# A change to a kernel

A Trainium2 kernel in raw Bass. Each change is traced through the code before it is run; then its result is given, and at the end why.

## The inputs

The reference program's inputs, by name, type and shape:

~~~text
x: float32 [32, 56, 128]
ctx_1024: float32 [32, 1500, 128]
L0_xattn_gamma: float32 [128]
L0_xattn_beta: float32 [128]
L1_xattn_Wqkv: float32 [128, 384]
L1_xattn_bqkv: float32 [384]
L1_xattn_Wos: float32 [128, 128]
L1_xattn_bos: float32 [128]
L1_xattn_Wq: float32 [128, 128]
L1_xattn_bq: float32 [128]
L1_xattn_Wkv: float32 [128, 256]
L1_xattn_bkv: float32 [256]
L1_xattn_Woc: float32 [128, 128]
L1_xattn_boc: float32 [128]
L1_xattn_W1: float32 [128, 512]
L1_xattn_b1: float32 [512]
L1_xattn_W2: float32 [512, 128]
L1_xattn_b2: float32 [128]
L2_xattn_Wq: float32 [128, 128]
L2_xattn_bq: float32 [128]
L2_xattn_Wk: float32 [128, 128]
L2_xattn_bk: float32 [128]
L2_xattn_Wv: float32 [128, 128]
L2_xattn_bv: float32 [128]
L2_xattn_W1: float32 [128, 128]
L2_xattn_b1: float32 [128]
L2_xattn_W2: float32 [128, 128]
L2_xattn_b2: float32 [128]
L2_xattn_W3: float32 [128, 128]
L2_xattn_b3: float32 [128]
L2_xattn_gamma: float32 [1]
L3_xattn_ln1_g: float32 [128]
L3_xattn_ln1_b: float32 [128]
L3_xattn_ln2_g: float32 [128]
L3_xattn_ln2_b: float32 [128]
L3_xattn_ln3_g: float32 [128]
L3_xattn_ln3_b: float32 [128]
L3_xattn_a1_wq: float32 [128, 128]
L3_xattn_a1_wk: float32 [128, 128]
L3_xattn_a1_wv: float32 [128, 128]
L3_xattn_a1_wo: float32 [128, 128]
L3_xattn_a1_bo: float32 [128]
L3_xattn_a2_wq: float32 [128, 128]
L3_xattn_a2_wk: float32 [128, 128]
L3_xattn_a2_wv: float32 [128, 128]
L3_xattn_a2_wo: float32 [128, 128]
L3_xattn_a2_bo: float32 [128]
L3_xattn_ff_w1: float32 [128, 1024]
L3_xattn_ff_b1: float32 [1024]
L3_xattn_ff_w2: float32 [512, 128]
L3_xattn_ff_b2: float32 [128]
L3_xattn_d_q1: float32 [1]
L3_xattn_d_k1: float32 [1]
L3_xattn_d_v1: float32 [1]
L3_xattn_d_w1: float32 [1]
L3_xattn_d_q2: float32 [1]
L3_xattn_d_k2: float32 [1]
L3_xattn_d_v2: float32 [1]
L3_xattn_d_w2: float32 [1]
~~~

## The kernel

This version passes the check below. Parts that the changes do not touch are left out, as marked.

~~~python
from contextlib import ExitStack
import concourse.bass as bass
from concourse import mybir
ALU = mybir.AluOpType
ACT = mybir.ActivationFunctionType
AX = mybir.AxisListType
F32 = mybir.dt.float32
F16 = mybir.dt.float16
BF16 = mybir.dt.bfloat16
B, NQ, NK, D = 32, 56, 1500, 128
H, DH = 16, 8
TOK = B * NQ
CH = 448
NCH = TOK // CH
KP, NJ = 125, 12
HQ = H * NQ
NT = HQ // 128
BANK = 512
HID = 4 * D
NF = HID // D
ROUND = 12582912.0
HALF_ROUND = 1024.0
SCALE = DH ** -0.5
# ... lines 24 to 28 left out
def tokens(n):
    return bass.ds(n * NQ, NQ)
def transfers(n, buffer, each=1, buffers=2):
    return (n - buffer) * (16 * each // buffers) + 16 * each
def wait_apart(engine, semaphore, value, beat):
    engine.wait_ge(semaphore, value)
    engine.sem_inc(beat, 1)
def sweep(engine, step, lag, buffers=2, aside=None, total=B):
    for n in range(4):
        step(n, n % buffers, lambda k, n=n: k <= n)
    if aside:
        aside()
    with engine.Fori(4 // buffers, total // buffers) as i:
        for r in range(buffers):
            step(i * buffers + r, r, lambda k: k >= 0)
    for n in range(total, total + lag):
        step(n, n % buffers, lambda k, n=n: n - k < total)
class Mem:
    pass
def memory(nc, ctx, tag):
    def sb(name, shape, dt=F32):
        return ctx.enter_context(nc.sbuf_tensor(tag + name, shape, dt))
    def ps(name, shape, dt=F32):
        return ctx.enter_context(nc.psum_tensor(tag + name, shape, dt))
# ... lines 53 to 107 left out
def load_phase(nc, m, w):
    with ExitStack() as ctx:
        sb, ps, sem = memory(nc, ctx, "load_")
# ... lines 111 to 115 left out
        first, turned, copied, clipped, exped, small = (
            sem(s) for s in ("first", "turned", "copied", "clipped", "exped", "small"))
# ... lines 118 to 170 left out
        sb, ps, sem = memory(nc, ctx, "l0_")
# ... lines 172 to 191 left out
                def step(n, r, live):
                    if live(4):
                        sp.wait_ge(turned, 3 * (n - 3))
                        sp.wait_ge(kv_done, n - 3)
                        sp.wait_ge(phi_ready, n - 3)
                    else:
                        sp.wait_ge(ones_set, 4)
                    rows = ctx_in[bass.ds(n, 1)].rearrange("o (p j) d -> (o p) j d", j=NJ)
                    for a, b in CN_PARTS:
                        sp.dma_start(cn[r][a:b, :, 0:D], rows[a:b]).then_inc(ctx_loaded[r], 16)
# ... lines 202 to 210 left out
                def step(n, p, live):
                    pool.wait_ge(turned_copied, 3 * n + 3)
                    pool.dma_start(ctx_turned[bass.ds(n, 1)].rearrange("o d k -> (o d) k"), ct[p][:, :]
                                   ).then_inc(ctx_stored[p], 16)
# ... lines 215 to 283 left out
                def step(n, p, live):
                    if live(4):
                        act.wait_ge(ratio_done, n - 3)
                        act.activation(den[p][:, :], ndp[:, p, NQ:2 * NQ], ACT.Identity, bias=m.eps6[:, 0:1]
                                       ).then_inc(den_shifted, 1)
                    if live(0):
                        act.wait_ge(clipped, n + 1)
                        act.activation(neg[p][:, :, :], neg[p][:, :, :], ACT.Exp).then_inc(exped, 1)
                        if live(2):
                            act.wait_ge(ctx_stored[p], transfers(n - 2, p))
                        for k in range(3):
                            act.wait_ge(turned, 3 * n + k + 1)
                            act.activation(ct[p][:, 500 * k:500 * k + 500], tp[:, k, 0:500], ACT.Copy
                                           ).then_inc(turned_copied, 1)
                sweep(act, step, 4)
class Norm:
    def __init__(self, sb, sem, tag, x, out, eps, gain=None, bias=None):
        self.x, self.out, self.eps, self.gain, self.bias = x, out, eps, gain, bias
# ... lines 302 to 309 left out
def norm_pe(pe, m, nm, bank, x_ready):
# ... lines 311 to 313 left out
    for c in range(NCH):
        pe.wait_ge(nm.squared, c + 1)
        pe.matmul(bank[32 * c:32 * c + 32, 4, 0:CH], m.mean[:, 0:32], nm.square[:, cols(c)], start=True, stop=True,
                  tile_position=(0, 32 * c)).then_inc(nm.var_ready, 1)
# ... lines 318 to 349 left out
def tokens_l0_l1(nc, m, w):
    with ExitStack() as ctx:
        sb, ps, sem = memory(nc, ctx, "t0_")
# ... lines 353 to 356 left out
        q_done, k_done, q_out, k_out = (sem(s) for s in ("q_done", "k_done", "q_out", "k_out"))
# ... lines 358 to 396 left out
def self_attention(nc, m, quantised):
    dt = BF16 if quantised else F32
    wv = m.a1wv[:, :] if quantised else m.wqkv[:, 2 * D:3 * D]
    with ExitStack() as ctx:
        sb, ps, sem = memory(nc, ctx, "s3_" if quantised else "s1_")
# ... lines 402 to 426 left out
        beat = sem("beat")
        with nc.Block() as block:
            @block.gpsimd
            def _(pool):
                def step(n, p, live):
                    if live(2):
                        pool.wait_ge(s_done, n - 1)
                    pool.tensor_tensor(qb[p][:, :].rearrange("p (h q) -> p h q", h=H),
                                       (m.qi if quantised else m.q)[:, tokens(n)].rearrange("p (o q) -> p o q", o=1)
                                       .to_broadcast([128, H, NQ]),
                                       m.mask_head[:, :].rearrange("p (h o) -> p h o", o=1)
                                       .to_broadcast([128, H, NQ]), ALU.mult).then_inc(q_spread, 1)
                sweep(pool, step, 0)
            @block.tensor
            def _(pe):
                def step(n, p, live):
# ... lines 443 to 459 left out
                    if live(2):
# ... lines 461 to 464 left out
                        for g in range(4):
                            last = pe.matmul(op[32 * g:32 * g + 32, p, 0:4 * NQ], vs[p][:, 32 * g:32 * g + 32],
                                             pt[p][:, 4 * NQ * g:4 * NQ * (g + 1)], start=True, stop=True,
                                             tile_position=(0, 32 * g))
# ... lines 469 to 476 left out
            def _(act):
                def step(n, p, live):
                    if live(0):
# ... lines 480 to 482 left out
                        if quantised:
# ... lines 484 to 486 left out
                            act.activation(e[p][:, :, :].rearrange("p t q -> p (t q)"), sp_[:, p, 0:NT * NQ], ACT.Exp,
                                           scale=m.alpha[:, 0:1]).then_inc(exped, 1)
# ... lines 489 to 499 left out
                    if live(0):
                        act.wait_ge(v_done, n + 1)
                        if quantised:
                            if live(1):
                                act.wait_ge(v_clipped, n)
                            act.activation(vr[:, :], vp[0:NQ, 0:D], ACT.Identity, bias=m.round[0:NQ, 0:1],
                                           scale=m.rdelta[0:NQ, 2:3]).then_inc(v_rounded, 1)
# ... lines 507 to 510 left out
                sweep(act, step, 1)
            @block.vector
            def _(dve):
                def spread(a):
                    return a[:, :].rearrange("p (t o) -> p t o", o=1).to_broadcast([128, NT, NQ])
                def shift(n, p, live):
# ... lines 517 to 519 left out
                    dve.tensor_reduce(top[:, :], sp_[:, p, 0:NT * NQ].rearrange("p (t q) -> p t q", t=NT),
                                      AX.X, ALU.max, negate=True).then_inc(top_ready, 1)
                    dve.wait_ge(top_ready, n + 1)
                    if live(1):
                        dve.wait_ge(exped, n)
                    dve.tensor_tensor(shifted[:, :, :], sp_[:, p, 0:NT * NQ].rearrange("p (t q) -> p t q", t=NT),
                                      spread(top), ALU.add).then_inc(s_shifted, 1)
                def copy_turned(n, p, live):
# ... lines 528 to 530 left out
                    dve.tensor_scalar(pt[1 - p][:, :], tp[0:NQ, 0, 0:HQ], 255.0, None, ALU.min).then_inc(p_copied, 1)
                def mask(n, p, live):
# ... lines 533 to 535 left out
                    dve.tensor_tensor(masked[:, :, :], op[:, p, 0:4 * NQ].rearrange("p (h q) -> p h q", h=4),
                                      m.mask_quad[:, :].rearrange("p (h o) -> p h o", o=1)
                                      .to_broadcast([128, 4, NQ]), ALU.mult).then_inc(o_masked, 1)
                def gather(n):
                    dve.wait_ge(o_masked, n - 1)
                    dve.reduce_sum(m.att[:, tokens(n - 2)], masked[:, :, :].rearrange("p h q -> p q h"), axis=AX.X
                                   ).then_inc(o_out, 1)
                def sums(n, p, live):
                    dve.wait_ge(exped, n + 1)
# ... lines 545 to 550 left out
                def step(n, p, live):
# ... lines 552 to 555 left out
                    if live(0) and quantised:
                        dve.wait_ge(summed, n + 1)
                        dve.tensor_scalar(total[:, :], total[:, :], m.delta[:, 3:4], None, ALU.mult
# ... lines 559 to 565 left out
                    if live(0) and quantised:
# ... lines 567 to 569 left out
                        dve.tensor_tensor(pn[:, :, :], e[p][:, :, :], spread(inv), ALU.mult).then_inc(weighed, 1)
                        dve.wait_ge(weighed, n + 1)
                        dve.tensor_scalar(pr[p][:, :, :], pn[:, :, :], ROUND, ROUND, ALU.add, ALU.subtract
                                          ).then_inc(p_ready, 1)
                    if not quantised:
# ... lines 575 to 582 left out
                        if live(0):
# ... lines 584 to 587 left out
                            dve.tensor_tensor(pr[p][:, :, :], e[p][:, :, :], spread(inv), ALU.mult).then_inc(p_ready, 1)
                    if live(0) and quantised:
# ... lines 590 to 592 left out
                        dve.tensor_scalar(vc[:, :], vr[:, :], ROUND, 127.0, ALU.subtract, ALU.min
# ... lines 594 to 598 left out
                sweep(dve, step, 2)
def tokens_l1_cross(nc, m):
    with ExitStack() as ctx:
        sb, ps, sem = memory(nc, ctx, "t1_")
# ... lines 603 to 607 left out
        with nc.Block() as block:
            @block.vector
            def _(dve):
                dve.reduce_sum(m.l2bs[:, :], m.l2b[:, :], axis=AX.X).then_inc(small, 1)
                dve.reciprocal(m.rdelta[:, :], m.delta[:, :]).then_inc(small, 1)
                for a in range(2):
                    d = lambda k: m.delta[:, 4 * a + k:4 * a + k + 1]
                    dve.tensor_scalar(m.alpha[:, a:a + 1], d(0), d(1), SCALE, ALU.mult, ALU.mult).then_inc(small, 1)
                    dve.tensor_scalar(m.oscale[:, a:a + 1], d(2), d(3), None, ALU.mult).then_inc(small, 1)
                for c in range(NCH):
                    dve.tensor_scalar(m.att[:, cols(c)], m.att[:, cols(c)], m.bqkv[:, 2:3], None, ALU.add
                                      ).then_inc(biased, 1)
                for c in range(NCH):
                    dve.wait_ge(o_done, c + 1)
                    dve.scalar_tensor_tensor(out=m.x[:, cols(c)], in0=bank[:, 4 + c, 0:CH], scalar=m.bos[:, 0:1],
                                             in1=m.x[:, cols(c)], op0=ALU.add, op1=ALU.add).then_inc(x_ready, 1)
                dve.wait_ge(x_ready, NCH)
                norm_dve(dve, m, n2, bank)
                for g in range(4):
                    for c in range(NCH):
                        i = g * NCH + c
                        dve.wait_ge(qs_high, i + 1)
                        dve.scalar_tensor_tensor(out=m.qst[32:64, g, cols(c)], in0=bank[32:64, 4 + i % 4, 0:CH],
                                                 scalar=m.bqs[32:64, g:g + 1], in1=m.qst[32:64, g, cols(c)],
                                                 op0=ALU.add, op1=ALU.subtract).then_inc(qs_low, 1)
            @block.scalar
            def _(act):
                norm_act(act, m, n2, bank)
                for c in range(NCH):
                    act.wait_ge(qh_done, c + 1)
                    act.activation(m.qh[:, cols(c)], bank[:, c, 0:CH], ACT.Identity, bias=m.bq[:, 0:1]
                                   ).then_inc(qh_out, 1)
                for g in range(4):
                    for c in range(NCH):
                        i = g * NCH + c
                        act.wait_ge(qs_done, i + 1)
                        act.activation(m.qst[:, g, cols(c)], bank[0:96, 4 + i % 4, 0:CH], ACT.Identity,
                                       bias=m.bqs[:, g:g + 1]).then_inc(qs_high, 1)
# ... lines 646 to 651 left out
                norm_pe(pe, m, n2, bank, x_ready)
                for c in range(NCH):
                    pe.wait_ge(n2.normed, c + 1)
                    pe.matmul(bank[:, c, 0:CH], m.wq[:, :], m.h[:, cols(c)], start=True, stop=True
                              ).then_inc(qh_done, 1)
                for g in range(4):
                    for c in range(NCH):
                        i = g * NCH + c
                        if i >= 4:
                            pe.wait_ge(qs_low, i - 3)
                        pe.matmul(bank[0:96, 4 + i % 4, 0:CH], m.wqs[:, g, :], m.h[:, cols(c)], start=True, stop=True
                                  ).then_inc(qs_done, 1)
def cross_attention(nc, m, ctx_turned):
    with ExitStack() as ctx:
# ... lines 666 to 678 stand in the diff
        stp = ps("stp", [128, 4, BANK])
        mxp = ps("mxp", [128, 2, BANK])
# ... lines 681 to 694 stand in the diff
        with nc.Block() as block:
            @block.sync
            def _(sp):
                sp.wait_ge(set_once, SETS)
                def load(n, p):
                    sp.dma_start(ct[p][:, :], ctx_turned[bass.ds(n, 1)].rearrange("o d k -> (o d) k")
                                 ).then_inc(ctx_loaded[p], 16)
                def step(n, p, live):
                    if live(0) and live(2):
                        sp.wait_ge(v_done, 3 * n - 3)
                    if live(0):
                        load(n, p)
                    if live(1):
                        r = 1 - p
                        if live(3):
                            wait_apart(sp, scored, NJ * (n - 2), beat)
                        sp.wait_ge(k_high, 3 * n)
                        for t in range(2):
                            for g in range(4):
                                sp.dma_start(ks[r][32 * t:32 * t + 32, g, 0:NK], kh[r][32 * g:32 * g + 32, 0:NK]
                                             ).then_inc(stacked[r], 16)
                        sp.wait_ge(k_low, 3 * n)
                        for g in range(4):
                            sp.dma_start(ks[r][64:96, g, 0:NK], kl[r][32 * g:32 * g + 32, 0:NK]
                                         ).then_inc(stacked[r], 16)
                sweep(sp, step, 1)
            @block.gpsimd
            def _(pool):
                for p in range(2):
                    pool.memset(ks[p][0:96, :, NK:W], 0.0).then_inc(set_once, 1)
# ... lines 725 to 748 stand in the diff
                pe.wait_ge(ones_set, 2)
                def project_k(n, p, k, live):
                    if k == 0:
# ... lines 752 to 771 stand in the diff
                                         m.wkv[:, D:2 * D], start=True, stop=True)
                    last.then_inc(v_done, 1)
                def piece(a, p, s, first):
                    if s == 0:
                        pe.wait_ge(k_high, 3 * a + 3)
                        pe.wait_ge(qh_spread, a + 1)
                    if s >= 2 or not first:
                        pe.wait_ge(piece_max, PIECES * a + s - 1)
                    pe.matmul(mxp[:, (PIECES * p + s) % 2, 0:500], qh[p][:, 128 * (s // 3):128 * (s // 3) + 128],
                              kh[p][:, 500 * (s % 3):500 * (s % 3) + 500], start=True, stop=True
                              ).then_inc(piece_done, 1)
                def score(a, p, j, first):
                    if j == 0:
                        pe.wait_ge(stacked[p], transfers(a, p, 12))
                        pe.wait_ge(qs_spread, a + 1)
                        pe.wait_ge(shift_laid, a + 1)
                    if j >= 2 or not first:
                        pe.wait_ge(exped, NJ * a + j - 1)
                    for g in range(4):
                        last = pe.matmul(stp[:, 2 * (j % 2) + g // 2, 224 * (g % 2):224 * (g % 2) + 224],
# ... lines 792 to 844 stand in the diff
                            if k == 0 and live(3):
                                act.wait_ge(weighed, NJ * (n - 2))
                            v = pp[0:KP, 0:512].rearrange("p (j c) -> p j c", j=4)
                            act.activation(vx[r][:, 4 * k:4 * k + 4, 0:4, 0:24],
                                           v[:, :, 0:96].rearrange("p j (g c) -> p j g c", g=4), ACT.Copy)
# ... lines 850 to 864 stand in the diff
                    dve.memset(ks[p][96:96 + NT, :, :], 1.0).then_inc(ones_set, 1)
                def gather(a, live3):
                    dve.wait_ge(weighed, NJ * (a + 1))
                    if live3:
                        dve.wait_ge(o_out, a)
                    dve.tensor_tensor(masked[:, :, :], pvp[:, 0:3 * NQ].rearrange("p (h q) -> p h q", h=3),
                                      m.mask_triple[:, :].rearrange("p (h o) -> p h o", o=1)
                                      .to_broadcast([128, 3, NQ]), ALU.mult).then_inc(o_masked, 1)
                    dve.tensor_copy(m.rb[:, tokens(a)], pvp[:, 3 * NQ:4 * NQ]).then_inc(o_masked, 1)
                    dve.wait_ge(o_masked, 2 * a + 1)
                    dve.reduce_sum(m.ra[:, tokens(a)], masked[:, :, :].rearrange("p h q -> p q h"), axis=AX.X
                                   ).then_inc(o_out, 1)
                def piece(a, p, s, first):
                    dve.wait_ge(piece_done, PIECES * a + s + 1)
                    if s == 0 and not first:
                        dve.wait_ge(top_ready, a)
                    dve.reduce_max(part[:, s // 3, s % 3:s % 3 + 1], mxp[:, (PIECES * p + s) % 2, 0:500], axis=AX.X
# ... lines 882 to 910 stand in the diff
                                dve.wait_ge(top_turned, n - 1)
                            dve.tensor_reduce(top[:, :], part[:, :, :], AX.X, ALU.max, negate=True
                                              ).then_inc(top_ready, 1)
                sweep(dve, step, 3)
def tokens_l1_l2(nc, m):
    with ExitStack() as ctx:
        sb, ps, sem = memory(nc, ctx, "t2_")
        bank = ps("bank", [128, 8, BANK])
        inv = sb("inv", [128, CH])
        boc = sb("boc", [128, 1])
        hid = sb("hid", [128, 4, CH])
        n3 = Norm(sb, sem, "n3", m.x, m.h, m.eps6)
        bias_done, bias_out, sums_done, inverted, spread, scaled, o_done, x_ready = (
            sem(s) for s in ("bias_done", "bias_out", "sums_done", "inverted", "spread", "scaled", "o_done", "x_ready"))
# ... lines 925 to 927 left out
        with nc.Block() as block:
            @block.vector
            def _(dve):
                dve.wait_ge(bias_done, 1)
                dve.tensor_tensor(boc[:, :], bank[:, 7, 0:1], m.boc[:, :], ALU.add).then_inc(bias_out, 1)
                dve.wait_ge(sums_done, 1)
                dve.reciprocal(inv[:, :], bank[:, 0, 0:CH]).then_inc(inverted, 1)
                for c in range(NCH):
                    for k, part in enumerate((m.ra, m.rb)):
                        dve.wait_ge(spread, 2 * c + k + 1)
                        dve.tensor_tensor(part[:, cols(c)], part[:, cols(c)], bank[:, 4 * k + c, 0:CH], ALU.mult
                                          ).then_inc(scaled, 1)
                dve.wait_ge(bias_out, 1)
                for c in range(NCH):
                    dve.wait_ge(o_done, c + 1)
                    dve.scalar_tensor_tensor(out=m.x[:, cols(c)], in0=bank[:, c, 0:CH], scalar=boc[:, 0:1],
                                             in1=m.x[:, cols(c)], op0=ALU.add, op1=ALU.add).then_inc(x_ready, 1)
                dve.wait_ge(x_ready, NCH)
                norm_dve(dve, m, n3, bank)
                for c in range(NCH):
                    dve.wait_ge(down_done, NF * (c + 1))
                    dve.scalar_tensor_tensor(out=m.x[:, cols(c)], in0=bank[:, 4 + c % 2, 0:CH], scalar=m.b2[:, 0:1],
                                             in1=m.x[:, cols(c)], op0=ALU.add, op1=ALU.add).then_inc(y_ready, 1)
                for c in range(NCH):
                    dve.wait_ge(q_done, c + 1)
                    dve.tensor_scalar(m.q[:, cols(c)], bank[:, 6 + c % 2, 0:CH], m.l2bq[:, 0:1], None, ALU.add
                                      ).then_inc(q_out, 1)
            @block.scalar
            def _(act):
                norm_act(act, m, n3, bank)
                for u in range(NU):
# ... lines 959 to 961 left out
                    act.activation(hid[:, u % 4, :], bank[:, u % 4, 0:CH], ACT.Gelu_apprx_tanh,
                                   bias=m.b1[:, u % NF:u % NF + 1]).then_inc(hid_ready, 1)
# ... lines 964 to 967 left out
            def _(pe):
                pe.matmul(bank[:, 7, 0:1], m.woca[:, :], m.bva[:, :], start=True, stop=False)
                pe.matmul(bank[:, 7, 0:1], m.wocb[:, :], m.bvb[:, :], start=False, stop=True).then_inc(bias_done, 1)
                for k, part in enumerate((m.ra, m.rb)):
                    for c in range(NCH):
                        last = pe.matmul(bank[32 * c:32 * c + 32, 0, 0:CH], m.den_rows[:, 32 * k:32 * k + 32],
                                         part[:, cols(c)], start=k == 0, stop=k == 1, tile_position=(0, 32 * c))
                last.then_inc(sums_done, 1)
                pe.wait_ge(inverted, 1)
                for c in range(NCH):
                    for k in range(2):
                        pe.matmul(bank[:, 4 * k + c, 0:CH], m.den_cols[32 * c:32 * c + 32, 128 * k:128 * k + 128],
                                  inv[32 * c:32 * c + 32, :], start=True, stop=True, tile_position=(32 * c, 0)
# ... lines 981 to 1019 left out
def full_attention(nc, m, ctx_in, ctx_turned):
    with ExitStack() as ctx:
        sb, ps, sem = memory(nc, ctx, "f2_")
# ... lines 1023 to 1025 left out
        PARTS = ((0, 112), (112, KP))
        cn = pair("cn", [KP, 2, NJ, D])
# ... lines 1028 to 1036 left out
        pt = pair("pt", [KP, NJ, ROWS])
        on = sb("on", [ROWS, D])
# ... lines 1039 to 1045 left out
        names = ("set_once", "q_copied", "bk_done", "s_done", "max_ready", "top_ready", "shift_ready",
                 "exped", "summed", "inverted", "p_turned", "p_copied", "o_done", "o_copied", "o_turned", "o_out")
        (set_once, q_copied, bk_done, s_done, max_ready, top_ready, shift_ready,
         exped, summed, inverted, p_turned, p_copied, o_done, o_copied, o_turned, o_out) = (sem(s) for s in names)
        beat = sem("beat")
# ... lines 1051 to 1054 left out
        with nc.Block() as block:
            @block.sync
            def _(sp):
                def step(n, p, live):
                    if live(0):
                        if live(2):
                            sp.wait_ge(s_done, 3 * n - 3)
                        for b in range(2):
                            sp.dma_start(ct[p][:, b, :],
                                         ctx_turned[bass.ds(2 * n + b, 1)].rearrange("o d k -> (o d) k")
                                         ).then_inc(ct_loaded[p], 16)
                    if live(1):
                        if live(3):
                            sp.wait_ge(o_done, n - 2)
                        for b in range(2):
                            rows = ctx_in[bass.ds(2 * (n - 1) + b, 1)].rearrange("o (p j) d -> (o p) j d", j=NJ)
                            for lo, hi in PARTS:
                                sp.dma_start(cn[1 - p][lo:hi, b, :, :], rows[lo:hi]).then_inc(cn_loaded[1 - p], 16)
# ... lines 1073 to 1078 left out
            def _(pe):
# ... lines 1080 to 1089 left out
                def step(n, p, live):
                    if live(0):
# ... lines 1092 to 1097 left out
                        for k in range(3):
                            if live(1):
                                pe.wait_ge(exped, 3 * n - 2 + k)
                            for b, c in enumerate(HALVES):
                                last = pe.matmul(sp_[c:c + 64, k, 0:500], ql[p][:, 1, c:c + 64],
                                                 ct[p][:, b, 500 * k:500 * k + 500], start=True, stop=True,
                                                 tile_position=(0, c))
# ... lines 1105 to 1125 left out
            def _(act):
                act.wait_ge(set_once, 2)
                def step(n, p, live):
# ... lines 1129 to 1135 left out
                    if live(1):
# ... lines 1137 to 1140 left out
                        for k in range(3):
                            act.activation(e[1 - p][:, 500 * k:500 * k + 500], sp_[:, k, 0:500], ACT.Exp,
                                           bias=shift[:, 0:1], accum_out=sums[1 - p][:, k:k + 1]).then_inc(exped, 1)
# ... lines 1144 to 1197 left out
def tokens_l2_l3(nc, m):
    with ExitStack() as ctx:
        sb, ps, sem = memory(nc, ctx, "t3_")
# ... lines 1201 to 1205 left out
        v_done, out_ready, s_done, gated, mixed, x_ready = (
            sem(s) for s in ("v_done", "out_ready", "s_done", "gated", "mixed", "x_ready"))
        q_done, k_done, q_rounded, k_rounded, q_clipped, k_clipped, q_out, k_out = (
            sem(s) for s in ("q_done", "k_done", "q_rounded", "k_rounded", "q_clipped", "k_clipped", "q_out", "k_out"))
        with nc.Block() as block:
# ... lines 1211 to 1231 left out
            def _(act):
# ... lines 1233 to 1237 left out
                for c in range(NCH):
                    act.wait_ge(q_done, c + 1)
                    act.activation(qr[:, cols(c)], bank[:, c, 0:CH], ACT.Identity, bias=m.round[:, 0:1],
                                   scale=m.rdelta[:, 0:1]).then_inc(q_rounded, 1)
                    act.wait_ge(k_done, c + 1)
                    act.activation(kr[:, cols(c)], bank[:, 4 + c, 0:CH], ACT.Identity, bias=m.round[:, 0:1],
                                   scale=m.rdelta[:, 1:2]).then_inc(k_rounded, 1)
# ... lines 1245 to 1267 left out
def tokens_l3_cross(nc, m):
    with ExitStack() as ctx:
        sb, ps, sem = memory(nc, ctx, "t4_")
# ... lines 1271 to 1275 left out
        with nc.Block() as block:
# ... lines 1277 to 1288 left out
            def _(act):
                norm_act(act, m, n5, bank)
                for c in range(NCH):
                    act.wait_ge(q_done, c + 1)
                    act.activation(qr[:, cols(c)], bank[:, c, 0:CH], ACT.Identity, bias=m.round[:, 0:1],
                                   scale=m.rdelta[:, 4:5]).then_inc(q_rounded, 1)
# ... lines 1295 to 1308 left out
def quantised_cross_attention(nc, m, ctx_turned):
    with ExitStack() as ctx:
        sb, ps, sem = memory(nc, ctx, "c3_")
# ... lines 1312 to 1330 left out
        pp = ps("pp", [128, BANK])
# ... lines 1332 to 1338 left out
        beat = sem("beat")
        with nc.Block() as block:
            @block.sync
            def _(sp):
                def step(n, p, live):
                    if live(2):
                        sp.wait_ge(proj_done, 6 * (n - 1))
                    sp.dma_start(ct[p][:, :], ctx_turned[bass.ds(n, 1)].rearrange("o d k -> (o d) k")
                                 ).then_inc(ctx_loaded[p], 16)
                sweep(sp, step, 0)
            @block.gpsimd
            def _(pool):
                for p in range(2):
                    pool.memset(ph[p][:, NK:W], 0.0).then_inc(set_once, 1)
                def step(n, p, live):
                    if live(2):
                        pool.wait_ge(s_done, 2 * NT * (n - 1))
                    pool.tensor_tensor(qb[p][:, :].rearrange("p (h q) -> p h q", h=H),
                                       m.qi[:, tokens(n)].rearrange("p (o q) -> p o q", o=1)
                                       .to_broadcast([128, H, NQ]),
                                       m.mask_head[:, :].rearrange("p (h o) -> p h o", o=1)
                                       .to_broadcast([128, H, NQ]), ALU.mult).then_inc(q_spread, 1)
                    for t in range(6):
                        i = 6 * n + t
                        rows, width = (128, 500) if t < 3 else (KP, 512)
                        if t >= 3 and live(2):
                            pool.wait_ge(weighed, NJ * (n - 2) + 4 * (t - 2))
                        if t < 3 and live(2):
                            pool.wait_ge(s_done, 2 * NT * (n - 1))
                        wait_apart(pool, proj_clipped, i + 1, beat)
                        out = (ki[p][:, 500 * t:500 * t + 500] if t < 3 else
                               vi[p][:, 4 * (t - 3):4 * (t - 3) + 4, :].rearrange("p j c -> p (j c)"))
                        pool.tensor_scalar(out, clipped[t % 2][0:rows, 0:width], -128.0, None, ALU.max
                                           ).then_inc(proj_ready, 1)
                sweep(pool, step, 0)
            @block.tensor
            def _(pe):
# ... lines 1376 to 1390 left out
                def score(a, p, t, h, first):
                    if t == 0 and h == 0:
                        pe.wait_ge(proj_ready, 6 * a + 3)
                        pe.wait_ge(q_spread, a + 1)
                    if t or not first:
                        pe.wait_ge(exped, 2 * NT * a + 2 * t + h - 1)
                    for k in range(2):
                        last = pe.matmul(sp_[:, 2 * h + k, 0:375], qb[p][:, 128 * t:128 * t + 128],
                                         ki[p][:, HALF * h + 375 * k:HALF * h + 375 * k + 375],
                                         start=True, stop=True)
                    last.then_inc(s_done, 1)
# ... lines 1402 to 1412 left out
                def weigh(a, p, j, first):
                    if j == 0:
                        pe.wait_ge(p_copied, 2 * NT * (a + 1))
                        pe.wait_ge(proj_ready, 6 * a + 6)
                        if not first:
                            pe.wait_ge(o_masked, a)
                    for g in range(4):
                        last = pe.matmul(op[32 * g:32 * g + 32, 0:224], vi[p][:, j, 32 * g:32 * g + 32],
                                         pt[p][:, j, 224 * g:224 * g + 224], start=j == 0, stop=j == NJ - 1,
                                         tile_position=(0, 32 * g))
                    last.then_inc(weighed, 1)
                def step(n, p, live):
                    for t in range(NT):
                        for h in range(2):
                            if live(1):
                                score(n - 1, 1 - p, t, h, not live(2))
                            if t < 2 and live(2):
                                turn(n - 2, p, NT - 2 + t, h, False)
                            if t >= 2 and live(1):
                                turn(n - 1, 1 - p, t - 2, h, not live(2))
                        if live(0) and t < 6:
                            project(n, p, t, live)
                        if 2 <= t and live(2):
                            for j in range(WEIGH[t - 2], WEIGH[t - 1]):
                                weigh(n - 2, p, j, not live(3))
                sweep(pe, step, 2)
            @block.scalar
            def _(act):
                def step(n, p, live):
                    for t in range(NT):
# ... lines 1443 to 1451 left out
                        if live(0) and t < 6:
# ... lines 1453 to 1456 left out
                            rows, width, d = (128, 500, 5) if t < 3 else (KP, 512, 6)
                            act.activation(rounded[t % 2][0:rows, 0:width], pp[0:rows, 0:width], ACT.Identity,
                                           bias=m.round[0:rows, 0:1], scale=m.rdelta[0:rows, d:d + 1]
# ... lines 1460 to 1462 left out
            def _(dve):
# ... lines 1464 to 1469 left out
                def clip(n, t, live):
# ... lines 1471 to 1474 left out
                    rows, width = (128, 500) if t < 3 else (KP, 512)
# ... lines 1476 to 1519 left out
def tokens_l3_end(nc, m, out_dram):
    with ExitStack() as ctx:
        sb, ps, sem = memory(nc, ctx, "t5_")
# ... lines 1523 to 1532 left out
        with nc.Block() as block:
# ... lines 1534 to 1574 left out
            def _(act):
                norm_act(act, m, n6, bank)
                for u in range(NU):
# ... lines 1578 to 1581 left out
                    act.activation(gel[:, u % 2, :], bank[:, 2 + u % 2, 0:CH], ACT.Gelu,
                                   bias=m.ffb1[:, NF + f:NF + f + 1]).then_inc(gelued, 1)
# ... lines 1584 to 1625 left out
def build(nc, w, out_dram):
    with ExitStack() as ctx:
        ctx.enter_context(nc.allow_non_contiguous_dma(reason="biases as columns, weights by head group"))
        m = Mem()
        def sb(name, shape, dt=F32):
            return ctx.enter_context(nc.sbuf_tensor(name, shape, dt))
# ... lines 1632 to 1637 left out
        m.mask_head, m.mask_quad = sb("mask_head_", [128, H]), sb("mask_quad_", [128, 4])
        m.mask_triple, m.mask_tile = sb("mask_triple_", [128, 3]), sb("mask_tile_", [NT, NT])
# ... lines 1640 to 1644 left out
        m.bqkv, m.bos, m.bq, m.bk, m.boc, m.b1, m.b2 = (
            sb(*a) for a in (("bqkv", [128, 3]), ("bos", [128, 1]), ("bq", [128, 1]), ("bk", [128, 1]),
                             ("boc", [128, 1]), ("b1", [128, NF]), ("b2", [128, 1])))
# ... lines 1648 to 1677 left out
                m.qst = c2.enter_context(nc.sbuf_tensor("qst", [96, 4, TOK], F16))
# ... lines 1679 to 1711 left out
        "mask_tile": np.eye(NT, dtype=np.float32),
# ... lines 1713 to 1727 left out
~~~

## The check

Each version is built for the chip and then run in the instruction-level simulator with its race detector on. The run must end, and the outputs must be finite and agree with the reference within bounds. A version can fail by a data race, a semaphore race, a deadlock, NaN or inf, wrong values, a read of memory that it has not written, or a refusal by the build. The simulator fills memory that was never written with NaN and refuses most reads of bytes that still belong to an earlier tile.

## Change 1, to the kernel above

~~~diff
--- before.py
+++ after.py
@@ -666,13 +666,16 @@
         sb, ps, sem = memory(nc, ctx, "c1_")
         pair = lambda name, shape, d=F32: [sb(f"{name}{p}", shape, d) for p in range(2)]
         W = NK + 4
+        GROUP = 3
         ct = pair("ct", [128, NK])
         kh, kl = pair("kh", [128, W], F16), pair("kl", [128, W], F16)
         ks = pair("ks", [96 + NT, 4, W], F16)
         vx = pair("vx", [KP, NJ, 8, 32])
         qh = pair("qb", [128, HQ], F16)
         qs = pair("qs", [96 + NT, HQ], F16)
-        e = sb("e", [KP, 4, HQ])
+        e = sb("e", [KP, 2 * GROUP, HQ])
+        kf = sb("kf", [128, 3, 500])
+        topt = sb("topt", [NT, 128])
         part = sb("part", [128, NT, 3])
         top = sb("top", [128, NT])
         masked = sb("masked", [128, 3, NQ])
@@ -681,14 +684,17 @@
         pvp = ps("pvp", [128, BANK])
         pp = ps("pp", [128, BANK])
         ctx_loaded, stacked = ([sem(f"{s}{p}") for p in range(2)] for s in ("ctx_loaded", "stacked"))
-        names = ("set_once", "k_done", "k_high", "k_low", "v_done", "v_laid", "qh_spread",
-                 "qs_spread", "piece_done", "piece_max", "top_ready", "top_turned", "shift_laid", "scored", "exped",
+        names = ("set_once", "k_done", "k_evicted", "k_high", "k_low", "v_done", "v_laid", "qh_spread",
+                 "qs_spread", "piece_done", "piece_max", "top_ready", "top_turned", "top_copied", "shift_laid", "scored", "exped",
                  "weighed", "o_masked", "o_out")
-        (set_once, k_done, k_high, k_low, v_done, v_laid, qh_spread,
-         qs_spread, piece_done, piece_max, top_ready, top_turned, shift_laid, scored, exped,
+        (set_once, k_done, k_evicted, k_high, k_low, v_done, v_laid, qh_spread,
+         qs_spread, piece_done, piece_max, top_ready, top_turned, top_copied, shift_laid, scored, exped,
          weighed, o_masked, o_out) = (sem(s) for s in names)
         PIECES = 3 * NT
         K_SLOTS, V_SLOTS = (2, 4, 6), (8, 9, 10)
+        SCORE_AT = 2
+        WEIGH_AT = {7: (2, 0), 10: (2, 1), 1: (3, 2), 4: (3, 3)}
+        GATHER_AT = 5
         SETS = 8
         ones_set = sem("ones_set")
         beat = sem("beat")
@@ -725,24 +731,50 @@
                     pool.memset(kh[p][:, NK:W], 0.0).then_inc(set_once, 1)
                     pool.memset(vx[p][:, :, 0:4, 3 * DH:32], 1.0).then_inc(set_once, 1)
                     pool.memset(vx[p][:, :, 4:8, DH:32], 1.0).then_inc(set_once, 1)
-                def step(n, p, live):
-                    if live(2):
-                        pool.wait_ge(piece_max, PIECES * (n - 1))
-                    pool.tensor_tensor(qh[p][:, :].rearrange("p (h q) -> p h q", h=H),
-                                       m.qh[:, tokens(n)].rearrange("p (o q) -> p o q", o=1)
-                                       .to_broadcast([128, H, NQ]),
-                                       m.mask_head[:, :].rearrange("p (h o) -> p h o", o=1)
-                                       .to_broadcast([128, H, NQ]), ALU.mult).then_inc(qh_spread, 1)
-                    if live(2):
-                        pool.wait_ge(scored, NJ * (n - 1))
+                def spread_queries(a, p, live):
+                    if live(3):
+                        pool.wait_ge(scored, NJ * (a - 1))
                     for g in range(4):
                         last = pool.tensor_tensor(
                             qs[p][0:96, 4 * NQ * g:4 * NQ * (g + 1)].rearrange("p (h q) -> p h q", h=4),
-                            m.qst[:, g, tokens(n)].rearrange("p (o q) -> p o q", o=1).to_broadcast([96, 4, NQ]),
+                            m.qst[:, g, tokens(a)].rearrange("p (o q) -> p o q", o=1).to_broadcast([96, 4, NQ]),
                             m.mask_quad[0:96, :].rearrange("p (h o) -> p h o", o=1).to_broadcast([96, 4, NQ]),
                             ALU.mult)
                     last.then_inc(qs_spread, 1)
-                sweep(pool, step, 0)
+                def split_keys(n, p, k, live):
+                    c = slice(500 * k, 500 * k + 500)
+                    if k == 0 and live(2):
+                        pool.wait_ge(stacked[p], transfers(n - 2, p, 12))
+                        pool.wait_ge(piece_max, PIECES * (n - 1))
+                    wait_apart(pool, k_evicted, 3 * n + k + 1, beat)
+                    pool.tensor_scalar(kh[p][:, c], kf[:, k, :], 1.0, 0.0, ALU.mult, ALU.add).then_inc(k_high, 1)
+                    pool.wait_ge(k_high, 3 * n + k + 1)
+                    pool.tensor_tensor(kl[p][:, c], kf[:, k, :], kh[p][:, c], ALU.subtract).then_inc(k_low, 1)
+                def lay_shift(a, p, more):
+                    if more:
+                        pool.wait_ge(k_low, 3 * a + 6)
+                    pool.wait_ge(top_copied, a + 1)
+                    pool.tensor_tensor(qs[p][96:96 + NT, :].rearrange("p (t c) -> p t c", t=NT),
+                                       topt[:, :].rearrange("p (o c) -> p o c", o=1).to_broadcast([NT, NT, 128]),
+                                       m.mask_tile[:, :].rearrange("p (t o) -> p t o", o=1)
+                                       .to_broadcast([NT, NT, 128]), ALU.mult).then_inc(shift_laid, 1)
+                def step(n, p, live):
+                    if live(1):
+                        spread_queries(n - 1, 1 - p, live)
+                    if live(0):
+                        if live(2):
+                            pool.wait_ge(shift_laid, n - 1)
+                            pool.wait_ge(piece_max, PIECES * (n - 1))
+                        pool.tensor_tensor(qh[p][:, :].rearrange("p (h q) -> p h q", h=H),
+                                           m.qh[:, tokens(n)].rearrange("p (o q) -> p o q", o=1)
+                                           .to_broadcast([128, H, NQ]),
+                                           m.mask_head[:, :].rearrange("p (h o) -> p h o", o=1)
+                                           .to_broadcast([128, H, NQ]), ALU.mult).then_inc(qh_spread, 1)
+                        for k in range(3):
+                            split_keys(n, p, k, live)
+                    if live(1):
+                        lay_shift(n - 1, 1 - p, live(0))
+                sweep(pool, step, 1)
             @block.tensor
             def _(pe):
                 pe.wait_ge(set_once, SETS)
@@ -752,20 +784,20 @@
                         pe.wait_ge(ctx_loaded[p], transfers(n, p))
                         if live(2):
                             pe.wait_ge(v_laid, 3 * n - 3)
-                            pe.wait_ge(shift_laid, n - 1)
+                            pe.wait_ge(top_copied, n - 1)
                         elif live(1):
-                            pe.wait_ge(k_low, 3 * n)
+                            pe.wait_ge(k_evicted, 3 * n)
                     else:
-                        pe.wait_ge(k_low, 3 * n + k)
+                        pe.wait_ge(k_evicted, 3 * n + k)
                     pe.matmul(pp[:, 0:500], m.wkv[:, 0:D], ct[p][:, 500 * k:500 * k + 500], start=True, stop=True
                               ).then_inc(k_done, 1)
                 def project_v(a, p, k, more):
                     if k:
                         pe.wait_ge(v_laid, 3 * a + k)
                     elif more:
-                        pe.wait_ge(k_low, 3 * a + 6)
+                        pe.wait_ge(k_evicted, 3 * a + 6)
                     else:
-                        pe.wait_ge(k_low, 3 * a + 3)
+                        pe.wait_ge(k_evicted, 3 * a + 3)
                     for c in range(4):
                         j = 4 * k + c
                         last = pe.matmul(pp[0:KP, 128 * c:128 * c + 128], ct[p][:, KP * j:KP * j + KP],
@@ -792,53 +824,62 @@
                                          ks[p][:, g, KP * j:KP * j + 128], qs[p][:, 224 * g:224 * g + 224],
                                          start=True, stop=True)
                     last.then_inc(scored, 1)
-                def weigh(a, p, j, first):
-                    pe.wait_ge(exped, NJ * a + j + 1)
-                    if j == 0:
+                def weigh(a, p, k, first):
+                    pe.wait_ge(exped, NJ * a + GROUP * (k + 1))
+                    if k == 0:
                         pe.wait_ge(v_laid, 3 * a + 3)
                         if not first:
                             pe.wait_ge(o_masked, 2 * a)
-                    for g in range(8):
-                        q = 32 * (g % 4)
-                        h, width, c = (3 * g, 3 * NQ, 0) if g < 4 else (8 + g, NQ, 3 * NQ)
-                        last = pe.matmul(pvp[q:q + 32, c:c + width], vx[p][:, j, g, :],
-                                         e[:, j % 4, NQ * h:NQ * h + width], start=(j == 0 and g < 4),
-                                         stop=j == NJ - 1, tile_position=(0, q), skip_group_check=True)
-                    last.then_inc(weighed, 1)
-                def step(n, p, live):
-                    for j in range(NJ):
-                        if j < 2 and live(3):
-                            weigh(n - 3, 1 - p, NJ - 2 + j, False)
-                        if j >= 2 and live(2):
-                            weigh(n - 2, p, j - 2, not live(3))
-                        if j in K_SLOTS and live(0):
-                            project_k(n, p, K_SLOTS.index(j), live)
-                        if j in V_SLOTS and live(1):
-                            project_v(n - 1, 1 - p, V_SLOTS.index(j), live(0))
-                        if live(1) and j == NJ - 1:
+                    for j in range(GROUP * k, GROUP * (k + 1)):
+                        for g in range(8):
+                            q = 32 * (g % 4)
+                            h, width, c = (3 * g, 3 * NQ, 0) if g < 4 else (8 + g, NQ, 3 * NQ)
+                            last = pe.matmul(pvp[q:q + 32, c:c + width], vx[p][:, j, g, :],
+                                             e[:, j % (2 * GROUP), NQ * h:NQ * h + width], start=(j == 0 and g < 4),
+                                             stop=j == NJ - 1, tile_position=(0, q), skip_group_check=True)
+                        last.then_inc(weighed, 1)
+                def step(n, p, live):
+                    for s in range(NJ):
+                        if s in WEIGH_AT:
+                            back, k = WEIGH_AT[s]
+                            if live(back):
+                                weigh(n - back, p if back == 2 else 1 - p, k, not live(back + 1))
+                        if s in K_SLOTS and live(0):
+                            project_k(n, p, K_SLOTS.index(s), live)
+                        if s in V_SLOTS and live(1):
+                            project_v(n - 1, 1 - p, V_SLOTS.index(s), live(0))
+                        if live(1) and s == NJ - 1:
                             pe.wait_ge(top_ready, n)
                             pe.wait_ge(v_laid, 3 * n)
                             pe.transpose(pp[0:NT, 0:128], top[:, :], m.ident[:, :]).then_inc(top_turned, 1)
-                        if live(1) and 2 * j < PIECES:
-                            piece(n - 1, 1 - p, 2 * j, not live(2))
-                        if live(2):
-                            score(n - 2, p, j, not live(3))
-                        if live(1) and 2 * j + 1 < PIECES:
-                            piece(n - 1, 1 - p, 2 * j + 1, not live(2))
+                        if live(1) and 2 * s < PIECES:
+                            piece(n - 1, 1 - p, 2 * s, not live(2))
+                        if s >= SCORE_AT and live(2):
+                            score(n - 2, p, s - SCORE_AT, not live(3))
+                        if s < SCORE_AT and live(3):
+                            score(n - 3, 1 - p, NJ + s - SCORE_AT, False)
+                        if live(1) and 2 * s + 1 < PIECES:
+                            piece(n - 1, 1 - p, 2 * s + 1, not live(2))
                 sweep(pe, step, 3)
             @block.scalar
             def _(act):
                 act.wait_ge(set_once, SETS)
+                def exponentials(a, j, later):
+                    act.wait_ge(scored, NJ * a + j + 1)
+                    if j >= 2 * GROUP or later:
+                        act.wait_ge(weighed, NJ * a + j + 1 - 2 * GROUP)
+                    act.activation(e[:, j % (2 * GROUP), :].rearrange("p (a c) -> p a c", a=2),
+                                   stp[0:KP, 2 * (j % 2):2 * (j % 2) + 2, 0:448], ACT.Exp, scale=SCALE
+                                   ).then_inc(exped, 1)
                 def step(n, p, live):
                     for j in range(NJ):
                         if live(0) and j in K_SLOTS:
                             k = K_SLOTS.index(j)
+                            if live(1):
+                                act.wait_ge(k_low, 3 * n - 2 + k)
                             act.wait_ge(k_done, 3 * n + k + 1)
-                            if k == 0 and live(2):
-                                act.wait_ge(stacked[p], transfers(n - 2, p, 12))
-                                act.wait_ge(piece_max, PIECES * (n - 1))
-                            act.activation(kh[p][:, 500 * k:500 * k + 500], pp[:, 0:500], ACT.Identity,
-                                           bias=m.bk[:, 0:1]).then_inc(k_high, 1)
+                            act.activation(kf[:, k, :], pp[:, 0:500], ACT.Identity, bias=m.bk[:, 0:1]
+                                           ).then_inc(k_evicted, 1)
                         if live(1) and j in V_SLOTS:
                             a, r, k = n - 1, 1 - p, V_SLOTS.index(j)
                             act.wait_ge(v_done, 3 * a + k + 1)
@@ -850,15 +891,11 @@
                             act.activation(vx[r][:, 4 * k:4 * k + 4, 4:8, 0:DH],
                                            v[:, :, 96:128].rearrange("p j (g c) -> p j g c", g=4), ACT.Copy
                                            ).then_inc(v_laid, 1)
-                        if live(2):
-                            a = n - 2
-                            act.wait_ge(scored, NJ * a + j + 1)
-                            if j >= 4 or live(3):
-                                act.wait_ge(weighed, NJ * a + j - 3)
-                            act.activation(e[:, j % 4, :].rearrange("p (a c) -> p a c", a=2),
-                                           stp[0:KP, 2 * (j % 2):2 * (j % 2) + 2, 0:448], ACT.Exp, scale=SCALE
-                                           ).then_inc(exped, 1)
-                sweep(act, step, 2)
+                        if j >= SCORE_AT and live(2):
+                            exponentials(n - 2, j - SCORE_AT, live(3))
+                        if j < SCORE_AT and live(3):
+                            exponentials(n - 3, NJ + j - SCORE_AT, True)
+                sweep(act, step, 3)
             @block.vector
             def _(dve):
                 for p in range(2):
@@ -882,29 +919,17 @@
                                    ).then_inc(piece_max, 1)
                 def step(n, p, live):
                     for j in range(NJ):
-                        if j == 1 and live(3):
+                        if j == GATHER_AT and live(3):
                             gather(n - 3, live(4))
                         if live(1) and j == NJ - 1:
-                            a, r = n - 1, 1 - p
                             dve.wait_ge(top_turned, n)
-                            if live(3):
-                                dve.wait_ge(scored, NJ * (n - 2))
-                            dve.tensor_tensor(qs[r][96:96 + NT, :].rearrange("p (t c) -> p t c", t=NT),
-                                              pp[0:NT, 0:128].rearrange("p (o c) -> p o c", o=1)
-                                              .to_broadcast([NT, NT, 128]),
-                                              m.mask_tile[:, :].rearrange("p (t o) -> p t o", o=1)
-                                              .to_broadcast([NT, NT, 128]), ALU.mult).then_inc(shift_laid, 1)
+                            if live(2):
+                                dve.wait_ge(shift_laid, n - 1)
+                            dve.tensor_copy(topt[:, :], pp[0:NT, 0:128]).then_inc(top_copied, 1)
                         if live(1) and 2 * j < PIECES:
                             piece(n - 1, 1 - p, 2 * j, not live(2))
                         if live(1) and 2 * j + 1 < PIECES:
                             piece(n - 1, 1 - p, 2 * j + 1, not live(2))
-                        if live(0) and j in K_SLOTS:
-                            k = K_SLOTS.index(j)
-                            dve.wait_ge(k_high, 3 * n + k + 1)
-                            c = slice(500 * k, 500 * k + 500)
-                            dve.scalar_tensor_tensor(out=kl[p][:, c], in0=pp[:, 0:500], scalar=m.bk[:, 0:1],
-                                                     in1=kh[p][:, c], op0=ALU.add, op1=ALU.subtract
-                                                     ).then_inc(k_low, 1)
                         if live(1) and 2 * j <= PIECES - 1 < 2 * j + 2:
                             dve.wait_ge(piece_max, PIECES * n)
                             if live(2):
~~~

### Trace

1. Hunks in order.
- Buffers: `e` grows from 4 to 6 slots; new `kf` [128,3,500] and `topt` [7,128], both fp32.
- Semaphores `k_evicted` and `top_copied` are new; `SCORE_AT`, `WEIGH_AT` and `GATHER_AT` are new constants.
- Pool: `spread_queries(n-1)`, then `qh`, then three `split_keys` writing `kh`/`kl`, then `lay_shift(n-1)` writing `qs[96:103]`; lag 1.
- PE: the waits guarding `pp` are renamed; `weigh` works by groups of 3; scores start at slot 2 and spill into slots 0 and 1 of the next step.
- ACT: evicts K into `kf`; exponentials move by two slots; lag 3.
- DVE: gather moves to slot 5; `topt` copy replaces the `qs` write; the `kl` write is gone.

2. Constants: NT=7, PIECES=21, NJ=12. PSUM holds `stp` 4, `mxp` 2, `pvp` 1, `pp` 1, so 8 banks. SBUF grows by 7168+6000+512 = 13680 bytes per partition. Printed buffers of this phase come to about 108.6 KB; the surrounding allocations are left out, so no total can be formed.

3. Is `kf` safe? ACT writes `kf[:, k]` after `k_low >= 3n-2+k`, the count after the subtract of n-1, piece k (3(n-1)+k+1). Pool reads after `k_evicted >= 3n+k+1`. For n=0 nothing precedes. For n=1, k=0 the wait is 1, met by step 0's first subtract. The subtract reads `kh` after `k_high >= 3n+k+1`, so the same-queue read is guarded too.

4. Are `kh` and `kl` free on rewriting? At k=0 Pool waits `stacked[p]` for n-2: n=2, p=0 gives 0·96+192 = 192, all twelve DMAs; n=4 gives 384. It also waits `piece_max >= 21(n-1)`, so every piece matmul of n-2 has finished. Those DMAs read both `kh` and `kl`. The next batch on `stacked[p]` is issued only after `k_high >= 3n+3`, which Pool raises after this wait, so later increments cannot meet the wait early. PE's own `stacked` wait is ordered by `scored` before the next batch.

5. `pp`, in PE order: K0, K1, K2, V0, V1, V2, transpose.
- K1 waits `k_evicted >= 3n+1`, V0 waits `3n+3`, V1 `v_laid`, the transpose `v_laid >= 3n`.
- K0 of the next step waits `top_copied >= n-1`, the DVE copy of the last transpose. At n=1 the only earlier use is K of step 0, and `k_evicted >= 3` covers it.
- At n=32 there is no K0, and V0 waits only `k_evicted >= 96`. Does the DVE read of step 31's transpose stay ordered? `score(30, 0)` at slot 2 waits `shift_laid >= 31`, whose Pool writer waited `top_copied >= 31`. Slot 2 precedes slot 8, so it is ordered.

6. `topt` and `qs`. DVE copies after `top_turned >= n` and `shift_laid >= n-1`, so Pool has read the previous contents. `lay_shift(n-1)` waits `top_copied >= n`. Rows 96:103 and 0:96 of `qs` were last read by score(n-3), and `spread_queries` waits `scored >= 12(n-2)` at n>=3; n=3 gives 12, exactly attention 0. Steps 1 and 2 fill fresh buffers. PE's score(a,0) waits both `qs_spread` and `shift_laid` at a+1, so all 103 rows are written.

7. Operand rules. Pool touches only SBUF here: `kf`, `kh`, `kl`, `topt`, `mask_tile`, `qs`. PSUM reads are left to ACT and DVE. `lay_shift` reads from partition 0 and writes from 96; both inputs start together. Core ownership on GpSimd makes the producer's semaphore matter, and `topt` comes from DVE through one. The Trainium skill does not say a shifted output start is refused on Pool, so a small doubt stays.

8. `e` slots. `j % 6` divides 12, so the prior holder is six scores back, and count 12a+j-5 is required, as written (`NJ*a + j + 1 - 2*GROUP`). With a=0, j=6 the wait is 1; a=1, j=0 gives 7, meaning score 6 of attention 0 is weighed. The group wait is `exped >= 12a + 3(k+1)`: 3, 6, 9, 12, matching `range(3k, 3k+3)`.

9. Can the PE/ACT cycle close? Middle step n, a=n-2.
- PE slot 7 weigh k=0 needs exp 2, at ACT slot 4. Exp 6 at ACT slot 8 needs weighed 12a+1, PE slot 7.
- PE slot 10 weigh k=1 needs exp 5, ACT slot 7. Exp 9 at slot 11 needs weighed 12a+4, PE slot 10.
- Slot 1 weigh k=2 of n-3 needs exp 8, from the previous step's slot 10. Exp 0 at slot 2 needs that group.
- Slot 4 weigh k=3 needs exp 11, ACT slot 1. Exp 3 at slot 5 needs weighed 12a-2, given by it.
- Scores wait for exp j-2, always an earlier slot, and the `stp` pair alternates with j.
Each edge points back in time.

10. Gather at slot 5 needs `weighed >= 12(n-2)`, finished by PE slot 4. PE can reach it: piece 9 needs `piece_max` for piece 7, done at DVE slot 3. The next `weigh` k=0 at slot 7 waits `o_masked >= 2(n-2)`, both increments of that gather, so `pvp` is not overwritten. PE's piece 13 at slot 6 needs piece 11's maximum, at DVE slot 5 after gather, itself already served. ACT's `vx` rewrite waits `weighed >= 12(n-2)` at slot 8, after PE slot 4.

11. Pool, SP and the rest. Pool step n first waits for scores 10, 11 of n-3, at PE slots 0 and 1, which need only earlier Pool results (`shift_laid` from step n-2). ACT's K0 needs `k_low` from Pool step n-1. `lay_shift(n-1)` needs the transpose at slot 11; PE reaches it with `k_evicted` from ACT and no `k_low` of step n. DVE's wait `shift_laid >= n-1` is Pool step n-1. SP stacks n-1 after `scored >= 12(n-2)`, PE slot 1, then loads n+1 after `v_done >= 3n`. No cycle appears.

12. Drain. n=32: pieces and V of 31, `lay_shift(31)` with `more` false. n=33: scores 0 to 9 of 31, groups 0 and 1, gather(30). n=34: scores 10, 11, exps, groups 2 and 3 with parity `1 - p`, gather(31). PE, ACT and DVE all sweep lag 3; Pool and SP lag 1 suffices. Nothing is left unpaired.

13. Values: `kf` holds pp+bk in fp32, `kh` its fp16 rounding and `kl` the remainder, the same split as before. `skip_group_check` and the start rule (j=0, g<4 clears bits) keep their order within `weigh`.

14. Weighing: no fault found. The riskiest new access is Pool's write of `qs[p][96:96 + NT]` from `topt`, closed by `pool.wait_ge(top_copied, a + 1)` and, for the overwritten rows, `pool.wait_ge(scored, NJ * (a - 1))`. Residual doubt lies in unseen space and the Pool partition shift. The forecast is a pass.

Verdict before the run: it passes the check (chance of passing: 87 in 100).

### Result

The version passed the check. It also gave the right result on a Trainium2 chip.

## Why change 1 passed

A near version failed with a data race:

~~~text
RaceCondition: Serialization hazard (Pool instruction with Q7 core 6 writing SBUF partitions 96-111 then Pool instruction with Q7 core 0 writing SBUF partitions 96-111): the earlier instruction is Pool instruction #108 and engine Pool is only synchronized with Pool instructions through #107 when the current instruction issues; two Q7 cores both reading, or both writing, the same 16 SBUF partitions at the same time can corrupt data and hang the Pool engine (seen on trn2 hardware). Make the Pool engine wait for the earlier instruction's completion before it issues the current one.
Earlier instruction:
[cut]
~~~

From that version to this one:

~~~diff
--- before.py
+++ after.py
@@ -751,5 +751,7 @@
                     pool.wait_ge(k_high, 3 * n + k + 1)
                     pool.tensor_tensor(kl[p][:, c], kf[:, k, :], kh[p][:, c], ALU.subtract).then_inc(k_low, 1)
-                def lay_shift(a, p):
+                def lay_shift(a, p, more):
+                    if more:
+                        pool.wait_ge(k_low, 3 * a + 6)
                     pool.wait_ge(top_copied, a + 1)
                     pool.tensor_tensor(qs[p][96:96 + NT, :].rearrange("p (t c) -> p t c", t=NT),
@@ -762,4 +764,5 @@
                     if live(0):
                         if live(2):
+                            pool.wait_ge(shift_laid, n - 1)
                             pool.wait_ge(piece_max, PIECES * (n - 1))
                         pool.tensor_tensor(qh[p][:, :].rearrange("p (h q) -> p h q", h=H),
@@ -771,5 +774,5 @@
                             split_keys(n, p, k, live)
                     if live(1):
-                        lay_shift(n - 1, 1 - p)
+                        lay_shift(n - 1, 1 - p, live(0))
                 sweep(pool, step, 1)
             @block.tensor
~~~

The place most easily broken is Pool's own order on SBUF partitions 96 to 111. `lay_shift` writes `qs[p][96:96 + NT, :]`. By the settled rule, cores count from the operand's start partition, so core 0 does that write. The full-height writes of `kl`, `kh` and `qh` start at partition 0, so core 6 serves 96 to 111. The GPSIMD skill page says a core starts the next instruction once its own share is done. Core 0 may therefore reach `lay_shift` while core 6 is still writing `kl`.

The message names exactly this: core 6 writing 96-111, then core 0 writing 96-111, with no completion wait between. It does not name buffers; the pair is likely the last `kl` subtract and `lay_shift`. The added `pool.wait_ge(k_low, 3 * a + 6)` closes it: with a = n-1 it asks for 3n+3, all three subtracts of step n. For the reverse order, `pool.wait_ge(shift_laid, n - 1)` makes the previous step's `lay_shift` finish before `qh` puts core 6 back there. `spread_queries` between them covers only partitions 0 to 95. At n=32 no new keys are split and `k_low` was already awaited to 96, so `more` may be false.

Before the change DVE wrote those `qs` rows, so Pool had no such pair. Each wait removed alone was not run.

The trace in hindsight. The pass was called rightly, but the risk that mattered was not closed. Step 7 came nearest and left it. It says core ownership "makes the producer's semaphore matter" and then checks only `topt` from DVE, not Pool's preceding write. Step 14 is false where it says the `qs` write is "closed by" the `top_copied` and `scored` waits: the near version has both and still races; `k_low >= 3 * a + 6` is also needed, and `shift_laid >= n - 1` guards the following `qh`. The counts in steps 2 to 6 and 8 to 10 recount correctly. The pass settles step 7's doubt about a shifted output start on Pool and step 2's doubt about space.

To carry over. When work moves to Pool with an operand starting at a partition other than 0, recount the Q7 cores from that start and look for a completion wait or an explicit drain against the other Pool instructions, before and after, that through another core read the same 16 partitions that it reads, or write the same 16 that it writes.
